# A change to a kernel

A Trainium2 kernel in raw Bass. Each change is traced through the code before it is run; then its result is given, and at the end why.

## The inputs

From the reference program:

~~~python
kernel_name = 'mk_conv_preact_d4_conv_nchw256_r2_007c32'
~~~

The reference program's inputs, by name, type and shape:

~~~text
x: float32 [2, 128, 48, 48]
L0_conv_pw_w: float32 [128, 128]
L0_conv_off_w: float32 [18, 128]
L0_conv_off_b: float32 [18]
L0_conv_dw_w: float32 [128, 3, 3]
L1_conv_w1: float32 [32, 128]
L1_conv_b1: float32 [32]
L1_conv_gamma: float32 [32]
L1_conv_beta: float32 [32]
L1_conv_w2: float32 [6272, 32]
L1_conv_b2: float32 [6272]
L2_conv_w_om: float32 [27, 128, 3, 3]
L2_conv_b_om: float32 [27]
L2_conv_w_dc: float32 [128, 128, 3, 3]
L2_conv_b_dc: float32 [128]
L3_conv_Wq: float32 [128, 128]
L3_conv_Wk: float32 [128, 128]
L3_conv_Wv: float32 [128, 128]
L3_conv_Wo: float32 [128, 128]
~~~

## The kernel

This version passes the check below. Parts that the changes do not touch are left out, as marked.

~~~python
from contextlib import ExitStack
import numpy as np
import concourse.bass as bass
from concourse import mybir
F32 = mybir.dt.float32
BF16 = mybir.dt.bfloat16
I32 = mybir.dt.int32
ALU = mybir.AluOpType
ACT = mybir.ActivationFunctionType
AX = mybir.AxisListType
B, C, H, W = 2, 128, 48, 48
S = H * W
N = B * S
GROUP = 4
ROWS = 8
CH = ROWS * W
NCH = S // CH
BANK = 512
K2 = 9
PW = 50
# ... lines 21 to 30 left out
RO = 32
# ... lines 32 to 39 left out
RP = 3 * RED
WQ = 4
HEADS, HD = 8, 16
NH = B * HEADS
KT = S // 128
QC = CH
# ... lines 46 to 57 stand in the diff
    def link(self, ins):
        self.count += 1
        ins.then_inc(self.sem, 1)
        self.eng.wait_ge(self.sem, self.base + self.count)
def semaphores(ctx, nc, prefix, names):
    return {n: ctx.enter_context(nc.semaphore(f"{prefix}_{n}")) for n in names.split()}
GN_SEMS = "stats means var std norm gchain "
def norm_vector(nc, dve, s, t, write, stats=None, loaded=None):
    chain = Chain(dve, s["gchain"])
# ... lines 67 to 75 left out
        last = nc.vector.bn_aggr(t["mv"][:, b, :], t["bst"][:, b, 0:stats, :].rearrange("p q e -> p (q e)"))
    chain.link(last)
    chain.link(nc.vector.tensor_tensor(t["msq"][:, :], t["mv"][:, :, 0], t["mv"][:, :, 0], ALU.mult))
    nc.vector.tensor_tensor(t["mv"][:, :, 1], t["mv"][:, :, 1], t["msq"][:, :], ALU.add).then_inc(s["stats"], 1)
# ... lines 80 to 89 left out
    nc.tensor.matmul(t["ps"][:, 0, 0:2 * B], t["gavg"][:, :], t["mv"][:, :, :].rearrange("p b e -> p (b e)"),
                     start=True, stop=True).then_inc(s["means"], 1)
# ... lines 92 to 94 left out
def window(img, b, r, ky, kx):
    at = (ROWS * r + ky) * PW + kx
# ... lines 97 to 100 left out
def sampling_layer(nc, g, modulated):
    TURNS = B * TILES // SLOTS
    with ExitStack() as ctx:
        def sb(name, shape, dt=F32):
            return ctx.enter_context(nc.sbuf_tensor(f"l{2 * modulated}_{name}", shape, dt))
        s = semaphores(ctx, nc, f"l{2 * modulated}", SAMPLE_SEMS)
        t = g
        ps = g["ps"]
# ... lines 109 to 127 left out
        else:
            wk = sb("wk", [128, K2, 128])
            offw, offb = g["off_w"], g["off_b"]
            xg = sb("xg", [128, N])
# ... lines 132 to 136 left out
        with nc.Block() as block:
# ... lines 138 to 146 left out
                        pool.sem_inc(s["passed"], 1)
# ... lines 148 to 252 left out
            def _(dve):
# ... lines 254 to 305 left out
                def sum_corners(turn, slot):
                    i = turn * SLOTS + slot
                    for gr in range(GROUPS):
                        dve.wait_ge(s["first_corner"], GROUPS * i + (gr + 1))
                        for j in range(1, 4):
                            for k in range(gr * GK, (gr + 1) * GK):
                                last = nc.vector.scalar_tensor_tensor(
# ... lines 313 to 408 left out
def involution_layer(nc, g):
    with ExitStack() as ctx:
        def sb(name, shape, dt=F32):
            return ctx.enter_context(nc.sbuf_tensor(f"l1_{name}", shape, dt))
        s = semaphores(ctx, nc, "l1", INV_SEMS)
        ps = g["ps"]
        xg = sb("xg", [128, N])
# ... lines 416 to 424 left out
        first = sb("first", [RP, 2, CH], BF16)
# ... lines 426 to 429 left out
        RING = K7
        ACC = 7
        PAIRS = B * NCH // 2
        TP, RW = 2 * TAPS, 2 * K7
# ... lines 434 to 449 left out
        with nc.Block() as block:
# ... lines 451 to 508 left out
            def _(dve):
# ... lines 510 to 541 left out
                def into_x(c):
                    xt = g["x"][:, bass.ds(c * CH, CH)]
                    nc.vector.tensor_tensor(xt, ps[:, ACC, 0:CH], xt, ALU.add).then_inc(s["added"], 1)
                STEPS = {2: (take_rest, 0), 5: (third_part, 0), 8: (take_rest, 1), 11: (third_part, 1)}
                def rows(pair, b, r2, first=False, last=False):
                    for row in range(RW):
                        half, ky = divmod(row, K7)
                        if row in STEPS and not last:
                            step, h = STEPS[row]
                            step(pair * 2 + (2 + h), h)
                        for kx in range(K7):
                            if kx == kind(row - 2)[2][0]:
                                dve.wait_ge(s["acc_mm"], pair * RW + (row + 1))
                            elif kx in ADDS_READING and not (first and row < 2):
                                dve.wait_ge(s["psum"], pair * pool_adds(RW) + (pool_adds(row - 2) + ADDS_READING[kx]))
                            dve.wait_ge(s["wgt_mm"], pair * TP + (row * K7 + kx + 1))
                            src = flat[:, bass.ds(b * IN + r2 * (2 * ROWS * IW) + (half * ROWS + ky) * IW,
                                                  ROWS * IW)] \
                                .rearrange("p (r w) -> p r w", w=IW)[:, :, kx:kx + W]
                            nc.vector.tensor_tensor(
                                prod[:, row % 2, kx, :].rearrange("p (r w) -> p r w", w=W),
                                ps[:, kx, 0:CH].rearrange("p (r w) -> p r w", w=W), src, ALU.mult) \
                                .then_inc(s["products"], 1)
                        if kind(row)[1]:
                            dve.wait_ge(s["products"], pair * TP + (row * K7 + K7 - 1 + RING))
                            nc.vector.tensor_tensor(prod[:, row % 2, 5, :], prod[:, row % 2, 5, :],
                                                    prod[:, row % 2, 4, :], ALU.add).then_inc(s["dsum"], 1)
                        if row == 1 and not first:
                            dve.wait_ge(s["acc_mm"], pair * RW + 2)
                            into_x(pair * 2 - 1)
                        if row == K7 + 1:
                            dve.wait_ge(s["acc_mm"], pair * RW + (K7 + 2))
                            into_x(pair * 2)
# ... lines 575 to 584 left out
            def _(pe):
# ... lines 586 to 595 left out
                def weights(pair, row, kx):
                    tap, k = row * K7 + kx, row * K7 % TAPS + kx
                    at = bass.ds(pair * (2 * CH) + (row // K7) * CH, CH)
# ... lines 599 to 603 left out
                def add(pair, row):
                    pe.wait_ge(s["psum"], pair * pool_adds(RW) + pool_adds(row + 1))
                    pe.wait_ge(s["dsum"], pair * vector_adds(RW) + vector_adds(row + 1))
                    pe.wait_ge(s["products"], pair * TP + ((row + 1) * K7 + RING))
# ... lines 608 to 614 left out
                def rows(pair, first):
                    pe.wait_ge(s["prepared"], pair * 2 + 2)
                    for row in range(RW):
                        for kx in range(K7):
                            weights(pair, row, kx)
                            if kx == ADD_AT and not (first and row < 2):
                                add(pair, row - 2)
                rows(0, True)
                with pe.Fori(1, PAIRS) as pair:
# ... lines 624 to 632 stand in the diff
            return ctx.enter_context(nc.sbuf_tensor(f"l3_{name}", shape, dt))
        s = semaphores(ctx, nc, "l3", ATT_SEMS)
        ps = g["ps"]
        xg = sb("xg", [128, N])
        part = sb("part", [128, B, 2, 3, S], BF16)
        rest = sb("rest", [128, 2, CH])
        v_all = sb("v_all", [128, NH, KT, HD])
        v_s = sb("v_s", [128, 2, KT, 32])
# ... lines 641 to 679 stand in the diff
        with nc.Block() as block:
            @block.sync
            def _(sp):
                def store(b):
                    for side in range(2):
                        sp.wait_ge(s["split"], (2 * b + side + 1) * NCH)
                        for p in range(3):
# ... lines 687 to 724 stand in the diff
                    sp.dma_start(out[b, :, r * CH:(r + 1) * CH], g["x"][:, c * CH:(c + 1) * CH]).then_inc(s["saved"], 16)
                sp.wait_ge(s["saved"], 16 * B * NCH)
            @block.gpsimd
            def _(pool):
                chain = Chain(pool, s["pchain"])
                chain.link(nc.gpsimd.memset(v_s[:, :, :, HD:32], 0.0))
                chain.link(nc.gpsimd.memset(ks[KROWS:KROWS + MROWS, :, :], 1.0))
                chain.link(nc.gpsimd.memset(o_s[:, :], 1.0))
                chain.link(nc.gpsimd.tensor_copy(identb[:, :], g["ident"][:, :]))
                nc.gpsimd.memset(v_s[:, :, :, HD:HD + 1], 1.0).then_inc(s["const"], 1)
                for b in range(B):
                    for side in range(2):
                        for r in range(NCH):
                            n = (2 * b + side) * NCH + r
                            pool.wait_ge(s["part2"], 2 * n + 2)
# ... lines 740 to 790 stand in the diff
                norm_scalar(nc, act, s, g)
                for b in range(B):
                    for side in range(2):
                        for r in range(NCH):
                            n = (2 * b + side) * NCH + r
                            act.wait_ge(s["proj"], n + 1)
# ... lines 797 to 847 stand in the diff
                    return nc.vector.tensor_scalar(xg[:, b * S:(b + 1) * S], g["x"][:, b * S:(b + 1) * S],
                                                   mean, rstd, ALU.subtract, ALU.mult)
                norm_vector(nc, dve, s, g, write, stats=TILES)
                for b in range(B):
                    for side in range(2):
                        for r in range(NCH):
                            n = (2 * b + side) * NCH + r
                            p0, p1 = (part[:, b, side, i, r * CH:(r + 1) * CH] for i in range(2))
                            dve.wait_ge(s["part1"], n + 1)
                            if n >= 2:
                                dve.wait_ge(s["split"], n - 1)
                            nc.vector.scalar_tensor_tensor(rest[:, n % 2, :], ps[:, n % 2, 0:CH],
                                                           HD ** -0.5 if side == 0 else 1.0, p0,
# ... lines 861 to 925 stand in the diff
                norm_tensor(nc, pe, s, g)
                for b in range(B):
                    pe.wait_ge(s["norm"], b + 1)
                    for side in range(2):
                        for r in range(NCH):
                            n = (2 * b + side) * NCH + r
                            if n >= 2:
                                pe.wait_ge(s["part2"], 2 * n - 3)
                            nc.tensor.matmul(ps[:, n % 2, 0:CH], g["wqk"][:, side, :],
                                             xg[:, b * S + r * CH:b * S + (r + 1) * CH],
# ... lines 936 to 1063 stand in the diff
    ("w1", [128, RP]), ("b1", [RP, 1]), ("gamma", [RP, 1]), ("beta", [RP, 1]),
    ("w2", [WQ * RED, TAPS * C // WQ]), ("b2", [TAPS, C]),
    ("w_om", [128, K2, RO]), ("b_om", [OT * RO, 1]), ("w_dc", [128, K2, 128]), ("b_dc", [128, 1]),
    ("wqk", [128, 2, 128]), ("wv", [128, 128]), ("wo", [128, 128]),
]
FIRST = 7
def load_first(sp, g):
    for b in range(B):
        sp.dma_start(g["x"][:, b * S:(b + 1) * S], g["in_x"][b, :, :]).then_inc(g["x_loaded"][b], 16)
    for name, shape in CONSTS[:FIRST]:
        sp.dma_start(g[name][:], g["consts"][name]).then_inc(g["first_loaded"], 16)
def load_rest(sp, g):
    for name, shape in CONSTS[FIRST:]:
        sp.dma_start(g[name][:], g["consts"][name]).then_inc(g["rest_loaded"], 16)
def split_weights(nc, dve, g):
    dve.wait_ge(g["rest_loaded"], 16 * (len(CONSTS) - FIRST))
    chain = Chain(dve, g["split"])
# ... lines 1081 to 1108 left out
        g["ps"] = ctx.enter_context(nc.psum_tensor("ps", [128, 8, BANK], F32))
# ... lines 1110 to 1127 left out
def lay_out(i):
# ... lines 1129 to 1131 left out
    base = np.stack([pos[:, :, None] // W - 1 + tap // 3, pos[:, :, None] % W - 1 + tap % 3], -1)
# ... lines 1133 to 1169 left out
~~~

## The check

Each version is built for the chip and then run in the instruction-level simulator with its race detector on. The run must end, and the outputs must be finite and agree with the reference within bounds. A version can fail by a data race, a semaphore race, a deadlock, NaN or inf, wrong values, a read of memory that it has not written, or a refusal by the build. The simulator fills memory that was never written with NaN and refuses most reads of bytes that still belong to an earlier tile. The race detector takes semaphore waits and drains, with what follows from them, as order. Queue order serves between TensorE's matmuls and transposes, except in the row-tile case below; on another engine it does not order a compute instruction's write after an earlier compute instruction's read, whatever the distance. It also counts as data races, when nothing orders them, two engines on one PSUM bank and 32-partition quadrant, reads included; two matmuls from different row tiles of one tiling mode into one bank and quadrant; and two Pool instructions in which different Q7 cores both read or both write the same 16 partitions, the cores being counted from each operand's start partition. A wait on an engine's compute instruction covers its earlier compute instructions. Most reads of SBUF or PSUM bytes last written under another tensor's name are refused, padding included.

## Change 1, to the kernel above

~~~diff
--- before.py
+++ after.py
@@ -46,12 +46,23 @@
 NQC = S // QC
 CHUNKS = NH * NQC
 CT = 4
-AHEAD = CT + 1
+BATCHES = CHUNKS // CT
+V_TILES = N // 128
+WPB = KT // 2
+WINDOWS = BATCHES * WPB
+WPC = 9
+WIDES = 4
+ALL_WIDES = CHUNKS * WPC
+LEAD = (CT + 1) * WPC
+ROWS_WARM = (14, 23, 32, 41)
+ROWS_AT = (0, 3, 5, 7)
+TURN_AT = 2
+Z_AT = (0, 1, 2, 3, 4, 5, 6, 7)
+ST_RING, AB, AB_RING, AV = 3, 3, 2, 7
 Q_PARTS = (0, 0, 0, 1, 1, 2)
 K_PARTS = (0, 1, 2, 0, 1, 0)
 KROWS = len(Q_PARTS) * HD
 MROWS = 3
-ERING = 3
 class Chain:
     def __init__(self, eng, sem):
         self.eng, self.sem, self.count, self.base = eng, sem, 0, 0
@@ -624,9 +635,39 @@
                     rows(pair, False)
                 add(PAIRS, -2)
                 add(PAIRS, -1)
-ATT_SEMS = GN_SEMS + ("const proj part1 part2 split v_mm v_all stored kmax0 kmax1 key0 key1 query0 query1 query2 "
-                      "v_slot st_mm exp av_mm a_mm max negmax nsplit rows_mm rows o_sb ot_mm ochain out z_in "
-                      "zt_mm zt z_mm z_added saved pchain passed")
+ATT_SEMS = GN_SEMS + ("const proj part1 part2 split stored kmax0 kmax1 key0 key1 query0 query1 query2 "
+                      "v_slot st_full st_free ab_full ab_free av_mm negmax nsplit o_sb ochain z_in "
+                      "z_added saved pchain")
+class Entries:
+    def __init__(self):
+        self.st, self.ab = {}, {}
+        for n in range(LEAD):
+            self.ab["max", n] = len(self.ab)
+            if n < V_TILES:
+                self.st["value", n] = len(self.st)
+            if n in ROWS_WARM:
+                self.st["rows", ROWS_WARM.index(n)] = len(self.st)
+        for w in range(WINDOWS):
+            gb, at = divmod(w, WPB)
+            if at == TURN_AT and gb:
+                self.ab["turn", gb - 1] = len(self.ab)
+            if gb == BATCHES - 1 and at in Z_AT:
+                self.st["z", Z_AT.index(at)] = len(self.st)
+            for j in range(WIDES):
+                if wide_of(w, j) < ALL_WIDES:
+                    self.ab["max", wide_of(w, j)] = len(self.ab)
+                for i in (2 * j, 2 * j + 1):
+                    self.st["score", w, i] = len(self.st)
+            if gb == BATCHES - 1 and at in Z_AT:
+                self.ab["z", Z_AT.index(at)] = len(self.ab)
+            if at in ROWS_AT and gb < BATCHES - 1:
+                self.st["rows", (gb + 1) * CT + ROWS_AT.index(at)] = len(self.st)
+        self.ab["turn", BATCHES - 1] = len(self.ab)
+        for c in range(len(Z_AT), B * NCH):
+            self.st["z", c] = len(self.st)
+            self.ab["z", c] = len(self.ab)
+def wide_of(w, j):
+    return LEAD + WIDES * w + j
 def attention_layer(nc, g, out):
     with ExitStack() as ctx:
         def sb(name, shape, dt=F32):
@@ -641,39 +682,45 @@
         qs = sb("qs", [KROWS + MROWS, 3, CT * QC], BF16)
         ks = sb("ks", [KROWS + MROWS, 2, S], BF16)
         ka = sb("ka", [KROWS, 2, S], BF16)
-        e = sb("e", [128, ERING, CT, QC])
-        mx = sb("mx", [128, 2, 3, NQC])
+        e = sb("e", [128, 2, 2 * CT, QC])
+        mx = sb("mx", [128, 2, 3, 3])
         nm = sb("nm", [128, 2, 3])
         nr = sb("nr", [128, 2, 3])
         nsp = sb("nsp", [128, 2, 3, MROWS], BF16)
         identb = sb("identb", [128, 128], BF16)
         o_s = sb("o_s", [128, QC])
         rec = sb("rec", [128, 3, CT])
-        o_t = sb("o_t", [128, CT + CHUNKS, 3, HD])
         z_in = sb("z_in", [128, 2, 3, C])
         z_t = sb("z_t", [128, 2, CH])
+        o_t = xg[:, :].rearrange("p (g i d) -> p g i d", i=3, d=HD)
         stack = nc.dram_tensor("qk_parts", [2 * 3 * B * 128, S], BF16).ap()
-        ST, AB, AV, MISC = 0, 3, 6, 7
-        RING = 3
         kmax = [s["kmax0"], s["kmax1"]]
         key = [s["key0"], s["key1"]]
         query = [s["query0"], s["query1"], s["query2"]]
         KEY_LOADS = 16 * len(K_PARTS)
-        PIECES = [[(0, 0, 0, CT * QC)],
-                  [(0, CT * QC, 0, S - CT * QC), (1, 0, S - CT * QC, 2 * CT * QC - S)],
-                  [(1, 2 * CT * QC - S, 0, CT * QC)]]
-        BATCHES = len(PIECES)
-        PAIRS = NH // 2
-        UNITS = CT * KT
-        V_TILES = N // 128
-        ROWS_AT = (1, 6, 10, 15)
-        TURN_AT = 3
-        Z_AT = {5 + 2 * c: c for c in range(NCH)}
-        def z_banks(c):
-            return (AB if c < NCH else ST + c % 2), AB + 1 + c % 2
+        no = Entries()
+        def pieces(gb):
+            at = 0
+            while at < CT * QC:
+                head, q0 = divmod(gb * CT * QC + at, S)
+                n = min(CT * QC - at, S - q0)
+                yield head, q0, at, n
+                at += n
+        QUERY_LOADS = [16 * len(Q_PARTS) * len(list(pieces(gb))) for gb in range(BATCHES)]
+        def query_total(gb):
+            return sum(QUERY_LOADS[gb % 3:gb + 1:3])
+        def last_batch(head):
+            return ((head + 1) * NQC - 1) // CT
+        def last_chunk(c):
+            b, r = divmod(c, NCH)
+            return ((b + 1) * HEADS - 1) * NQC + r
+        def st_bank(n):
+            return n % ST_RING
+        def ab_bank(n):
+            return AB + 2 * (n % AB_RING)
         def gather_heads(engine, c):
             b, r = divmod(c, NCH)
-            g0 = CT + b * HEADS * NQC + r
+            g0 = b * HEADS * NQC + r
             return engine.tensor_copy(
                 z_in[:, c % 2, :, :].rearrange("p i (h d) -> p i h d", d=HD),
                 o_t[:, g0:g0 + (HEADS - 1) * NQC + 1:NQC, :, :].rearrange("p h i d -> p i h d"))
@@ -687,38 +734,38 @@
                             r0 = (side * 3 + p) * B * 128 + b * 128
                             sp.dma_start(stack[r0:r0 + 128, :], part[:, b, side, p, :]).then_inc(s["stored"], 16)
                     sp.wait_ge(s["stored"], 16 * 3 * 2 * (b + 1))
-                def keys(n, tile, slot, sem):
+                def keys(n, tile, sem):
                     for i, p in enumerate(K_PARTS):
-                        sp.dma_start(tile[HD * i:HD * (i + 1), slot, :],
-                                     stack[bass.ds(n * HD + (3 + p) * B * 128, HD), :]).then_inc(sem[slot], 16)
-                def queries(m, k):
-                    for head, q0, at, n in PIECES[k]:
+                        r0 = (3 + p) * B * 128 + n * HD
+                        sp.dma_start(tile[HD * i:HD * (i + 1), n % 2, :], stack[r0:r0 + HD, :]) \
+                            .then_inc(sem[n % 2], 16)
+                def queries(gb):
+                    for head, q0, at, n in pieces(gb):
                         for i, p in enumerate(Q_PARTS):
-                            sp.dma_start(qs[HD * i:HD * (i + 1), k, at:at + n],
-                                         stack[bass.ds(m * (2 * HD) + (head * HD + p * B * 128), HD), q0:q0 + n]) \
-                                .then_inc(query[k], 16)
+                            r0 = p * B * 128 + head * HD
+                            sp.dma_start(qs[HD * i:HD * (i + 1), gb % 3, at:at + n], stack[r0:r0 + HD, q0:q0 + n]) \
+                                .then_inc(query[gb % 3], 16)
                 store(0)
-                queries(0, 0)
-                keys(0, ka, 0, kmax)
-                queries(0, 1)
-                keys(0, ks, 0, key)
-                keys(1, ka, 1, kmax)
-                keys(1, ks, 1, key)
-                queries(0, 2)
+                queries(0)
+                keys(0, ka, kmax)
+                queries(1)
+                keys(0, ks, key)
+                keys(1, ka, kmax)
+                keys(1, ks, key)
+                queries(2)
                 store(1)
-                with sp.Fori(0, PAIRS - 1) as m:
-                    sp.wait_ge(s["a_mm"], m * (2 * NQC * KT) + NQC * KT)
-                    keys(m * 2 + 2, ka, 0, kmax)
-                    sp.wait_ge(s["st_mm"], m * (BATCHES * UNITS) + UNITS)
-                    queries(m + 1, 0)
-                    sp.wait_ge(s["a_mm"], m * (2 * NQC * KT) + 2 * NQC * KT)
-                    keys(m * 2 + 3, ka, 1, kmax)
-                    sp.wait_ge(s["st_mm"], m * (BATCHES * UNITS) + 2 * UNITS)
-                    keys(m * 2 + 2, ks, 0, key)
-                    queries(m + 1, 1)
-                    sp.wait_ge(s["st_mm"], m * (BATCHES * UNITS) + 3 * UNITS)
-                    queries(m + 1, 2)
-                    keys(m * 2 + 3, ks, 1, key)
+                for gb in range(BATCHES):
+                    for n in range(2, NH):
+                        if (NQC * (n - 1) * WPC - LEAD) // (WIDES * WPB) == gb - 1:
+                            sp.wait_ge(s["ab_full"], no.ab["max", NQC * (n - 1) * WPC - 1] + 1)
+                            keys(n, ka, kmax)
+                    if gb and gb + 2 < BATCHES:
+                        sp.wait_ge(s["st_full"], no.st["score", gb * WPB - 1, 2 * CT - 1] + 1)
+                        queries(gb + 2)
+                    for n in range(2, NH):
+                        if last_batch(n - 2) == gb - 1:
+                            sp.wait_ge(s["st_full"], no.st["score", gb * WPB - 1, 2 * CT - 1] + 1)
+                            keys(n, ks, key)
                 for c in range(B * NCH):
                     sp.wait_ge(s["z_added"], c + 1)
                     b, r = divmod(c, NCH)
@@ -740,51 +787,39 @@
                             nc.gpsimd.tensor_tensor(part[:, b, side, 2, r * CH:(r + 1) * CH], rest[:, n % 2, :],
                                                     part[:, b, side, 1, r * CH:(r + 1) * CH], ALU.subtract) \
                                 .then_inc(s["split"], 1)
-                def take_v(n, slot):
-                    nc.gpsimd.tensor_copy(
-                        v_s[:, slot, :, 0:HD],
-                        v_all[:, :, :, :].rearrange("p n t d -> p (n t d)")[:, bass.ds(n * (KT * HD), KT * HD)]
-                        .rearrange("p (t d) -> p t d", d=HD)).then_inc(s["v_slot"], 1)
-                def split_max(ga, slot):
+                pool.wait_ge(s["const"], 1)
+                def take_v(n):
+                    nc.gpsimd.tensor_copy(v_s[:, n % 2, :, 0:HD], v_all[:, n, :, :]).then_inc(s["v_slot"], 1)
+                def split_max(ga):
+                    slot = ga % 2
                     pool.wait_ge(s["negmax"], ga + 1)
-                    pool.sem_inc(s["passed"], 1)
+                    if ga >= 2:
+                        pool.wait_ge(s["st_full"], no.st["rows", ga - 2] + 1)
                     n1, n2, n3 = (nsp[:, slot, :, i] for i in range(3))
                     chain.link(nc.gpsimd.tensor_copy(n1, nm[:, slot, :]))
                     chain.link(nc.gpsimd.tensor_tensor(nr[:, slot, :], nm[:, slot, :], n1, ALU.subtract))
-                    pool.sem_inc(s["passed"], 1)
                     chain.link(nc.gpsimd.tensor_copy(n2, nr[:, slot, :]))
                     nc.gpsimd.tensor_tensor(n3, nr[:, slot, :], n2, ALU.subtract).then_inc(s["nsplit"], 1)
-                for ga in range(AHEAD):
-                    if ga >= 2:
-                        pool.wait_ge(s["rows_mm"], ga - 1)
-                    split_max(ga, ga % 2)
-                pool.wait_ge(s["v_all"], V_TILES)
-                pool.wait_ge(s["const"], 1)
-                pool.sem_inc(s["passed"], 1)
-                take_v(0, 0)
-                def pair(m, last):
-                    for k in range(BATCHES):
-                        if k == 0 or (k == 2 and not last):
-                            pool.wait_ge(s["av_mm"], m * (BATCHES * KT) + (k * KT + ERING))
-                            pool.sem_inc(s["passed"], 1)
-                            take_v(m * 2 + 1 + k // 2, 1 - k // 2)
-                        for i in range(CT):
-                            ahead = k * CT + i + AHEAD
-                            if not (last and ahead >= 2 * NQC):
-                                pool.wait_ge(s["rows_mm"], m * (2 * NQC) + (ahead - 1))
-                                split_max(m * (2 * NQC) + ahead, ahead % 2)
-                start = chain.count
-                with pool.Fori(0, PAIRS - 1) as m:
-                    chain.base = m * (3 * 2 * NQC)
-                    pair(m, False)
-                links = chain.count - start
-                assert links == 3 * 2 * NQC
-                chain.base, chain.count = 0, start + links * (PAIRS - 1)
-                pair(PAIRS - 1, True)
-                pool.wait_ge(s["out"], PAIRS * BATCHES // B + 2)
-                for c in range(NCH):
+                for ga in range(CT):
+                    split_max(ga)
+                pool.wait_ge(s["st_free"], no.st["value", V_TILES - 1] + 1)
+                take_v(0)
+                take_v(1)
+                split_max(CT)
+                for gb in range(BATCHES):
+                    for i in range(CT):
+                        ga = gb * CT + CT + 1 + i
+                        if ga < CHUNKS:
+                            split_max(ga)
+                        if i == 0:
+                            for n in range(2, NH):
+                                if last_batch(n - 2) == gb - 1:
+                                    pool.wait_ge(s["av_mm"], gb * WPB)
+                                    take_v(n)
+                for c in range(len(Z_AT)):
+                    pool.wait_ge(s["ab_free"], no.ab["turn", last_chunk(c) // CT] + 1)
                     if c >= 2:
-                        pool.wait_ge(s["zt_mm"], c - 1)
+                        pool.wait_ge(s["st_full"], no.st["z", c - 2] + 1)
                     gather_heads(nc.gpsimd, c).then_inc(s["z_in"], 1)
             @block.scalar
             def _(act):
@@ -797,51 +832,54 @@
                             nc.scalar.activation(part[:, b, side, 0, r * CH:(r + 1) * CH], ps[:, n % 2, 0:CH],
                                                  ACT.Copy, scale=HD ** -0.5 if side == 0 else 1.0) \
                                 .then_inc(s["part1"], 1)
-                def take_values(n):
+                act.wait_ge(s["const"], 1)
+                def take_value(n):
                     b, t = divmod(n, TILES)
-                    act.wait_ge(s["v_mm"], n + 1)
+                    at = no.st["value", n]
+                    act.wait_ge(s["st_full"], at + 1)
                     nc.scalar.copy(v_all[:, b * HEADS:(b + 1) * HEADS, t, :],
-                                   ps[:, ST + n % 2, 0:128].rearrange("p (h d) -> p h d", d=HD)) \
-                        .then_inc(s["v_all"], 1)
-                act.wait_ge(s["const"], 1)
-                act.sem_inc(s["exp"], RING)
-                def exp(step, kt, i):
-                    slot = kt % ERING
-                    act.wait_ge(s["st_mm"], step * CT + (i + 1))
-                    act.wait_ge(s["av_mm"], step + 1)
-                    nc.scalar.activation(e[:, slot, i, :], ps[:, ST + (kt * CT + i) % RING, 0:QC], ACT.Exp).then_inc(s["exp"], 1)
-                def rows(gr, slot, i):
-                    act.wait_ge(s["rows_mm"], gr + 1)
-                    nc.scalar.copy(qs[KROWS:KROWS + MROWS, slot, i * QC:(i + 1) * QC],
-                                   ps[KROWS:KROWS + MROWS, MISC, 0:QC]).then_inc(s["rows"], 1)
-                for ga in range(AHEAD):
-                    for n in range(ga * KT // 2, min((ga + 1) * KT // 2, V_TILES)):
-                        take_values(n)
-                    if ga:
-                        rows(ga - 1, 0, ga - 1)
-                for i in range(CT):
-                    exp(0, 0, i)
-                def pair(m, last):
-                    for k in range(BATCHES):
-                        gb = m * BATCHES + k
-                        end = last and k == BATCHES - 1
-                        for kt in range(KT):
-                            if not (end and kt == KT - 1):
-                                for i in range(CT):
-                                    exp(gb * KT + (kt + 1), kt + 1, i)
-                            if kt in ROWS_AT and not end:
-                                i = ROWS_AT.index(kt)
-                                rows(gb * CT + (CT + i), (k + 1) % BATCHES, i)
-                        act.wait_ge(s["av_mm"], gb * KT + (KT + ERING))
-                        act.wait_ge(s["ot_mm"], gb + 1)
-                        nc.scalar.copy(o_s[:, :], ps[:, AV, 0:QC]).then_inc(s["o_sb"], 1)
-                with act.Fori(0, PAIRS - 1) as m:
-                    pair(m, False)
-                pair(PAIRS - 1, True)
-                for c in range(NCH, B * NCH):
-                    act.wait_ge(s["zt_mm"], c + 1)
-                    act.wait_ge(s["z_mm"], c - 1)
-                    nc.scalar.copy(z_t[:, c % 2, :], ps[:, z_banks(c)[0], 0:CH]).then_inc(s["zt"], 1)
+                                   ps[:, st_bank(at), 0:128].rearrange("p (h d) -> p h d", d=HD)) \
+                        .then_inc(s["st_free"], 1)
+                def exp(w, i):
+                    at = no.st["score", w, i]
+                    act.wait_ge(s["st_full"], at + 1)
+                    if w >= 2:
+                        act.wait_ge(s["av_mm"], w - 1)
+                    nc.scalar.activation(e[:, w % 2, i, :], ps[:, st_bank(at), 0:QC], ACT.Exp).then_inc(s["st_free"], 1)
+                def take_rows(ga):
+                    at = no.st["rows", ga]
+                    act.wait_ge(s["st_full"], at + 1)
+                    nc.scalar.copy(qs[KROWS:KROWS + MROWS, ga // CT % 3, ga % CT * QC:(ga % CT + 1) * QC],
+                                   ps[KROWS:KROWS + MROWS, st_bank(at), 0:QC]).then_inc(s["st_free"], 1)
+                def take_sums(gb):
+                    act.wait_ge(s["av_mm"], (gb + 1) * WPB)
+                    if gb:
+                        act.wait_ge(s["ab_full"], no.ab["turn", gb - 1] + 1)
+                    nc.scalar.copy(o_s[:, :], ps[:, AV, 0:QC]).then_inc(s["o_sb"], 1)
+                def take_z(c):
+                    at = no.st["z", c]
+                    act.wait_ge(s["st_full"], at + 1)
+                    if c >= 2:
+                        act.wait_ge(s["ab_full"], no.ab["z", c - 2] + 1)
+                    nc.scalar.copy(z_t[:, c % 2, :], ps[:, st_bank(at), 0:CH]).then_inc(s["st_free"], 1)
+                for n in range(LEAD):
+                    if n < V_TILES:
+                        take_value(n)
+                    if n in ROWS_WARM:
+                        take_rows(ROWS_WARM.index(n))
+                for w in range(WINDOWS):
+                    gb, at = divmod(w, WPB)
+                    if gb == BATCHES - 1 and at in Z_AT:
+                        take_z(Z_AT.index(at))
+                    for i in range(2 * CT):
+                        exp(w, i)
+                    if at == 0 and gb:
+                        take_sums(gb - 1)
+                    if at in ROWS_AT and gb < BATCHES - 1:
+                        take_rows((gb + 1) * CT + ROWS_AT.index(at))
+                take_sums(BATCHES - 1)
+                for c in range(len(Z_AT), B * NCH):
+                    take_z(c)
             @block.vector
             def _(dve):
                 def write(b, mean, rstd):
@@ -861,65 +899,52 @@
                                                            ALU.mult, ALU.subtract).then_inc(s["part2"], 1)
                             dve.wait_ge(s["part2"], 2 * n + 1)
                             nc.vector.tensor_copy(p1, rest[:, n % 2, :]).then_inc(s["part2"], 1)
-                dve.sem_inc(s["max"], RING)
-                def reduce(ga, slot, u):
-                    dve.wait_ge(s["a_mm"], ga * KT + (u + 1))
-                    nc.vector.tensor_reduce(mx[:, slot, u // NQC, u % NQC:u % NQC + 1],
-                                            ps[:, AB + u % RING, 0:CH], AX.X, ALU.max).then_inc(s["max"], 1)
-                    if u == KT - 1:
-                        dve.wait_ge(s["max"], ga * KT + (KT + RING))
-                        nc.vector.tensor_reduce(nm[:, slot, :], mx[:, slot, :, :], AX.X, ALU.max, negate=True) \
+                def reduce(n):
+                    ga, u = divmod(n, WPC)
+                    at = no.ab["max", n]
+                    if u == 0 and ga >= 2:
+                        dve.wait_ge(s["nsplit"], ga - 1)
+                    dve.wait_ge(s["ab_full"], at + 1)
+                    nc.vector.tensor_reduce(mx[:, ga % 2, u // 3, u % 3:u % 3 + 1],
+                                            ps[:, ab_bank(at):ab_bank(at) + 2, 0:CH], AX.XY, ALU.max) \
+                        .then_inc(s["ab_free"], 1)
+                    if u == WPC - 1:
+                        dve.wait_ge(s["ab_free"], at + 1)
+                        nc.vector.tensor_reduce(nm[:, ga % 2, :], mx[:, ga % 2, :, :], AX.X, ALU.max, negate=True) \
                             .then_inc(s["negmax"], 1)
-                for ga in range(AHEAD):
-                    if ga >= 2:
-                        dve.wait_ge(s["nsplit"], ga - 1)
-                    for u in range(KT):
-                        reduce(ga, ga % 2, u)
-                def normalise(at):
-                    dve.wait_ge(s["ot_mm"], at + 1)
-                    sums = ps[:, MISC, 0:3 * 128].rearrange("p (t i d) -> p t i d", t=3, d=32)
+                def normalise(gb):
+                    at = no.ab["turn", gb]
+                    dve.wait_ge(s["ab_full"], at + 1)
+                    sums = ps[:, ab_bank(at), 0:3 * 128].rearrange("p (t i d) -> p t i d", t=3, d=32)
                     nc.vector.reciprocal(rec[:, :, :], sums[:, :, :, HD]).then_inc(s["ochain"], 1)
-                    dve.wait_ge(s["ochain"], at + 1)
-                    size = CT * 3 * HD
+                    dve.wait_ge(s["ochain"], gb + 1)
                     nc.vector.tensor_tensor(
-                        o_t[:, :, :, :].rearrange("p g t d -> p (g t d)")[:, bass.ds(at * size, size)]
-                        .rearrange("p (i t d) -> p t i d", t=3, d=HD),
+                        o_t[:, gb * CT:(gb + 1) * CT, :, :].rearrange("p i t d -> p t i d"),
                         sums[:, :, :, 0:HD], rec[:, :, :].unsqueeze(3).to_broadcast([128, 3, CT, HD]), ALU.mult) \
-                        .then_inc(s["out"], 1)
-                def pair(m, last):
-                    for k in range(BATCHES):
-                        for kt in range(KT):
-                            for i in range(CT):
-                                ahead, u = divmod(k * UNITS + kt * CT + i, KT)
-                                ahead += AHEAD
-                                if not (last and ahead >= 2 * NQC):
-                                    if u == 2:
-                                        dve.wait_ge(s["nsplit"], m * (2 * NQC) + (ahead - 1))
-                                    reduce(m * (2 * NQC) + ahead, ahead % 2, u)
-                                if kt == TURN_AT + 1 and i == 0:
-                                    normalise(m * BATCHES + k)
-                            if last and k == BATCHES - 1:
-                                if kt in Z_AT:
-                                    c = Z_AT[kt]
-                                    dve.wait_ge(s["zt_mm"], c + 1)
-                                    nc.vector.tensor_copy(z_t[:, c % 2, :], ps[:, z_banks(c)[0], 0:CH]) \
-                                        .then_inc(s["zt"], 1)
-                                if kt - 1 in Z_AT:
-                                    add_z(Z_AT[kt - 1])
+                        .then_inc(s["ab_free"], 1)
                 def add_z(c):
-                    dve.wait_ge(s["z_mm"], c + 1)
+                    at = no.ab["z", c]
+                    dve.wait_ge(s["ab_full"], at + 1)
                     xt = g["x"][:, c * CH:(c + 1) * CH]
-                    nc.vector.tensor_tensor(xt, ps[:, z_banks(c)[1], 0:CH], xt, ALU.add).then_inc(s["z_added"], 1)
-                with dve.Fori(0, PAIRS - 1) as m:
-                    pair(m, False)
-                pair(PAIRS - 1, True)
-                normalise(PAIRS * BATCHES)
-                dve.wait_ge(s["out"], PAIRS * BATCHES + 2)
-                for c in range(NCH, B * NCH + 2):
+                    nc.vector.tensor_tensor(xt, ps[:, ab_bank(at), 0:CH], xt, ALU.add).then_inc(s["ab_free"], 1)
+                for n in range(LEAD):
+                    reduce(n)
+                for w in range(WINDOWS):
+                    gb, at = divmod(w, WPB)
+                    if at == TURN_AT and gb:
+                        normalise(gb - 1)
+                    for j in range(WIDES):
+                        if wide_of(w, j) < ALL_WIDES:
+                            reduce(wide_of(w, j))
+                    if gb == BATCHES - 1 and at in Z_AT:
+                        add_z(Z_AT.index(at))
+                normalise(BATCHES - 1)
+                dve.wait_ge(s["ab_free"], no.ab["turn", BATCHES - 1] + 1)
+                for c in range(len(Z_AT), B * NCH + 2):
                     if c < B * NCH:
-                        dve.wait_ge(s["zt_mm"], c - 1)
+                        dve.wait_ge(s["st_full"], no.st["z", c - 2] + 1)
                         gather_heads(nc.vector, c).then_inc(s["z_in"], 1)
-                    if c >= NCH + 2:
+                    if c >= len(Z_AT) + 2:
                         add_z(c - 2)
             @block.tensor
             def _(pe):
@@ -936,128 +961,116 @@
                                              start=True, stop=True).then_inc(s["proj"], 1)
                 pe.wait_ge(s["part2"], 2 * 2 * B * NCH)
                 pe.wait_ge(s["const"], 1)
-                pe.sem_inc(s["av_mm"], ERING)
-                def scores(m, step, chunk, kt):
-                    i = chunk % CT
-                    if chunk % NQC == 0 and kt == 0:
-                        pe.wait_ge(key[chunk // NQC % 2], m * KEY_LOADS + (chunk // NQC // 2 + 1) * KEY_LOADS)
-                    pe.wait_ge(s["exp"], step * CT + (i + 1))
-                    nc.tensor.matmul(ps[:, ST + (kt * CT + i) % RING, 0:QC], ks[:, chunk // NQC % 2, kt * 128:(kt + 1) * 128],
-                                     qs[:, chunk // CT % BATCHES, i * QC:(i + 1) * QC], start=True, stop=True) \
-                        .then_inc(s["st_mm"], 1)
-                def by_query(m, chunk, u):
-                    if chunk % CT == 0 and u == 0:
-                        turn, slot = divmod(chunk // CT, BATCHES)
-                        loads = 16 * len(Q_PARTS) * len(PIECES[slot])
-                        pe.wait_ge(query[slot], m * loads + (turn + 1) * loads)
-                    if chunk % NQC == 0 and u == 0:
-                        pe.wait_ge(kmax[chunk // NQC % 2], m * KEY_LOADS + (chunk // NQC // 2 + 1) * KEY_LOADS)
-                    pe.wait_ge(s["max"], m * (2 * NQC * KT) + (chunk * KT + u + 1))
-                    q0 = chunk % CT * QC + (u // NQC) * 128
-                    nc.tensor.matmul(ps[:, AB + u % RING, 0:CH], qs[0:KROWS, chunk // CT % BATCHES, q0:q0 + 128],
-                                     ka[:, chunk // NQC % 2, (u % NQC) * CH:(u % NQC + 1) * CH],
-                                     start=True, stop=True).then_inc(s["a_mm"], 1)
-                def rows(gr, slot):
-                    pe.wait_ge(s["nsplit"], gr + 1)
+                def enter_st(at):
+                    if at >= ST_RING:
+                        pe.wait_ge(s["st_free"], at - ST_RING + 1)
+                    return st_bank(at)
+                def enter_ab(at):
+                    if at >= AB_RING:
+                        pe.wait_ge(s["ab_free"], at - AB_RING + 1)
+                    return ab_bank(at)
+                def score(w, i):
+                    gb, at = divmod(w, WPB)
+                    kt, j = 2 * at + i // CT, i % CT
+                    head, first = divmod(gb * CT + j, NQC)
+                    if i < CT and at == 0 and (first == 0 or j == 0):
+                        pe.wait_ge(key[head % 2], (head // 2 + 1) * KEY_LOADS)
+                    if i == 0 and at == 0:
+                        pe.wait_ge(s["st_free"], no.st["rows", gb * CT + CT - 1] + 1)
+                    bank = enter_st(no.st["score", w, i])
+                    nc.tensor.matmul(ps[:, bank, 0:QC], ks[:, head % 2, kt * 128:(kt + 1) * 128],
+                                     qs[:, gb % 3, j * QC:(j + 1) * QC], start=True, stop=True) \
+                        .then_inc(s["st_full"], 1)
+                def by_query(n):
+                    ga, u = divmod(n, WPC)
+                    head = ga // NQC
+                    if u == 0 and ga % CT == 0:
+                        pe.wait_ge(query[ga // CT % 3], query_total(ga // CT))
+                    if u == 0 and ga % NQC == 0:
+                        pe.wait_ge(kmax[head % 2], (head // 2 + 1) * KEY_LOADS)
+                    bank = enter_ab(no.ab["max", n])
+                    q0 = ga % CT * QC + u // 3 * 128
+                    for h in range(2):
+                        k0 = (u % 3 * 2 + h) * CH
+                        last = nc.tensor.matmul(ps[:, bank + h, 0:CH], qs[0:KROWS, ga // CT % 3, q0:q0 + 128],
+                                                ka[:, head % 2, k0:k0 + CH], start=True, stop=True)
+                    last.then_inc(s["ab_full"], 1)
+                def rows(ga):
+                    pe.wait_ge(s["nsplit"], ga + 1)
+                    bank = enter_st(no.st["rows", ga])
                     for i in range(3):
-                        last = nc.tensor.matmul(ps[KROWS:KROWS + MROWS, MISC, i * 128:(i + 1) * 128],
-                                                nsp[:, slot, i, :], identb[:, :], start=True, stop=True,
+                        last = nc.tensor.matmul(ps[KROWS:KROWS + MROWS, bank, i * 128:(i + 1) * 128],
+                                                nsp[:, ga % 2, i, :], identb[:, :], start=True, stop=True,
                                                 tile_position=(0, KROWS))
-                    last.then_inc(s["rows_mm"], 1)
+                    last.then_inc(s["st_full"], 1)
+                def weigh(w):
+                    gb, at = divmod(w, WPB)
+                    pe.wait_ge(s["st_free"], no.st["score", w, 2 * CT - 1] + 1)
+                    if at == 0:
+                        if gb:
+                            pe.wait_ge(s["o_sb"], gb)
+                        pe.wait_ge(s["v_slot"], (gb * CT + CT - 1) // NQC + 1)
+                    for h in range(2):
+                        for i in range(CT):
+                            last = nc.tensor.matmul(ps[32 * i:32 * i + 32, AV, 0:QC],
+                                                    v_s[:, (gb * CT + i) // NQC % 2, 2 * at + h, :],
+                                                    e[:, w % 2, h * CT + i, :],
+                                                    start=(at == 0 and h == 0), stop=(at == WPB - 1 and h == 1),
+                                                    tile_position=(0, 32 * i))
+                    last.then_inc(s["av_mm"], 1)
                 def turn_sums(gb):
+                    pe.wait_ge(s["o_sb"], gb + 1)
+                    bank = enter_ab(no.ab["turn", gb])
                     for i in range(3):
-                        last = nc.tensor.transpose(ps[:, MISC, i * 128:(i + 1) * 128], o_s[:, i * 128:(i + 1) * 128],
+                        last = nc.tensor.transpose(ps[:, bank, i * 128:(i + 1) * 128], o_s[:, i * 128:(i + 1) * 128],
                                                    g["ident"][:, :])
-                    last.then_inc(s["ot_mm"], 1)
-                def values(n):
-                    if n >= 2:
-                        pe.wait_ge(s["v_all"], n - 1)
-                    nc.tensor.matmul(ps[:, ST + n % 2, 0:128], xg[:, n * 128:(n + 1) * 128], g["wv"][:, :],
-                                     start=True, stop=True).then_inc(s["v_mm"], 1)
-                for ga in range(AHEAD):
-                    for u in range(KT):
-                        by_query(0, ga, u)
-                        if u % 2 and ga * KT + u < 2 * V_TILES:
-                            values((ga * KT + u) // 2)
-                    if ga:
-                        if ga >= 2:
-                            pe.wait_ge(s["rows"], ga - 1)
-                        rows(ga - 1, (ga - 1) % 2)
-                pe.wait_ge(s["rows"], CT)
-                pe.wait_ge(s["v_all"], V_TILES)
-                for i in range(CT):
-                    scores(0, 0, i, 0)
-                def pair(m, last):
-                    for k in range(BATCHES):
-                        gb = m * BATCHES + k
-                        end = last and k == BATCHES - 1
-                        if k < 2:
-                            pe.wait_ge(s["v_slot"], m * 2 + (k + 1))
-                        for kt in range(KT):
-                            if kt == KT - 1 and not end:
-                                pe.wait_ge(s["rows"], gb * CT + 2 * CT)
-                            for i in range(CT):
-                                ahead, u = divmod(k * UNITS + kt * CT + i, KT)
-                                if not (last and ahead + AHEAD >= 2 * NQC):
-                                    by_query(m, ahead + AHEAD, u)
-                                if kt + 1 < KT:
-                                    scores(m, gb * KT + (kt + 1), k * CT + i, kt + 1)
-                                elif not end:
-                                    scores(m, gb * KT + KT, (k + 1) * CT + i, 0)
-                            pe.wait_ge(s["exp"], gb * UNITS + (CT * (kt + 1) + RING))
-                            if kt == 0:
-                                pe.wait_ge(s["o_sb"], gb + 1)
-                            for i in range(CT):
-                                last_mm = nc.tensor.matmul(
-                                    ps[32 * i:32 * i + 32, AV, 0:QC], v_s[:, (k * CT + i) // NQC, kt, :],
-                                    e[:, kt % ERING, i, :],
-                                    start=(kt == 0), stop=(kt == KT - 1), tile_position=(0, 32 * i))
-                            last_mm.then_inc(s["av_mm"], 1)
-                            if kt in ROWS_AT and not end:
-                                i = ROWS_AT.index(kt)
-                                pe.wait_ge(s["rows"], gb * CT + (CT + i))
-                                pe.wait_ge(s["out"], gb + (kt > TURN_AT) + 1)
-                                rows(gb * CT + (CT + i), (CT + i) % 2)
-                            if kt == TURN_AT:
-                                if not end:
-                                    pe.wait_ge(s["rows"], gb * CT + (CT + 1))
-                                turn_sums(gb)
-                            if end:
-                                if kt - 1 in Z_AT:
-                                    project(Z_AT[kt - 1])
-                                if kt in Z_AT:
-                                    turn_heads(Z_AT[kt])
+                    last.then_inc(s["ab_full"], 1)
+                def value(n):
+                    bank = enter_st(no.st["value", n])
+                    nc.tensor.matmul(ps[:, bank, 0:128], xg[:, n * 128:(n + 1) * 128], g["wv"][:, :],
+                                     start=True, stop=True).then_inc(s["st_full"], 1)
                 def turn_heads(c):
                     pe.wait_ge(s["z_in"], c + 1)
-                    if c == 0:
-                        pe.wait_ge(s["max"], CHUNKS * KT + RING)
-                    elif c <= NCH:
-                        pe.wait_ge(s["zt"], c)
-                    else:
-                        pe.wait_ge(s["zt"], c - 1)
+                    bank = enter_st(no.st["z", c])
                     for i in range(3):
-                        last = nc.tensor.transpose(ps[:, z_banks(c)[0], i * 128:(i + 1) * 128], z_in[:, c % 2, i, :],
+                        last = nc.tensor.transpose(ps[:, bank, i * 128:(i + 1) * 128], z_in[:, c % 2, i, :],
                                                    g["ident"][:, :])
-                    last.then_inc(s["zt_mm"], 1)
+                    last.then_inc(s["st_full"], 1)
                 def project(c):
-                    pe.wait_ge(s["zt"], c + 1)
-                    if c >= 2:
-                        pe.wait_ge(s["z_added"], c - 1)
-                    nc.tensor.matmul(ps[:, z_banks(c)[1], 0:CH], g["wo"][:, :], z_t[:, c % 2, :],
-                                     start=True, stop=True).then_inc(s["z_mm"], 1)
-                pe.sem_inc(s["o_sb"], 1)
-                pe.sem_inc(s["out"], 1)
-                with pe.Fori(0, PAIRS - 1) as m:
-                    pair(m, False)
-                pair(PAIRS - 1, True)
-                pe.wait_ge(s["o_sb"], PAIRS * BATCHES + 1)
-                pe.wait_ge(s["out"], PAIRS * BATCHES + 1)
-                turn_sums(PAIRS * BATCHES)
-                turn_heads(NCH)
-                for c in range(NCH, B * NCH):
-                    if c + 1 < B * NCH:
-                        turn_heads(c + 1)
-                    project(c)
+                    pe.wait_ge(s["st_free"], no.st["z", c] + 1)
+                    bank = enter_ab(no.ab["z", c])
+                    nc.tensor.matmul(ps[:, bank, 0:CH], g["wo"][:, :], z_t[:, c % 2, :],
+                                     start=True, stop=True).then_inc(s["ab_full"], 1)
+                for n in range(LEAD):
+                    by_query(n)
+                    if n < V_TILES:
+                        value(n)
+                    if n in ROWS_WARM:
+                        rows(ROWS_WARM.index(n))
+                for w in range(WINDOWS):
+                    gb, at = divmod(w, WPB)
+                    if at == TURN_AT and gb:
+                        turn_sums(gb - 1)
+                    if gb == BATCHES - 1 and at in Z_AT:
+                        turn_heads(Z_AT.index(at))
+                    for j in range(WIDES):
+                        if wide_of(w, j) < ALL_WIDES:
+                            by_query(wide_of(w, j))
+                        score(w, 2 * j)
+                        score(w, 2 * j + 1)
+                    if gb == BATCHES - 1 and at in Z_AT:
+                        project(Z_AT.index(at))
+                    if w:
+                        weigh(w - 1)
+                    if at in ROWS_AT and gb < BATCHES - 1:
+                        rows((gb + 1) * CT + ROWS_AT.index(at))
+                weigh(WINDOWS - 1)
+                turn_sums(BATCHES - 1)
+                for c in range(len(Z_AT), B * NCH + 1):
+                    if c < B * NCH:
+                        turn_heads(c)
+                    if c > len(Z_AT):
+                        project(c - 1)
 CONSTS = [
     ("ident", [128, 128]), ("gavg", [128, 128]), ("base", [128, TILES * 2 * K2]),
     ("pw", [128, 128]), ("off_w", [128, 1, RO]), ("off_b", [OT * RO, 1]), ("dw", [128, K2]),
~~~

### Trace

1. Hunks in the diff's order.
- Constants: new windows, leads, rings and AV=7. From the printed sizes, S=2304, N=4608, CH=QC=384, NCH=NQC=6, KT=18, NH=16, CHUNKS=96, BATCHES=24, V_TILES=36, WPB=9, WINDOWS=216, ALL_WIDES=864 and LEAD=45.
- `ATT_SEMS`: per-kind semaphores replaced by st_full/st_free and ab_full/ab_free; z_added kept. `Entries` numbers the ring entries.
- Buffers: `e` is [128,2,8,384], `mx` is [128,2,3,3], and `o_t` is a view of `xg`. ST uses banks 0-2, AB uses pairs 3-4 and 5-6, AV uses bank 7.
- SP: static loops for keys and queries; the final store loop is untouched.
- Pool: static split_max, take_v and gathers for c=0..7.
- ACT: value, exp, rows and z copies, with st_free increments, and the sums copy, with o_sb.
- DVE: two-bank reduces, normalise and add_z, with ab_free increments.
- PE: enter_st/enter_ab, wide queries, windows and the tail.

2. Entry numbering against issue order. Does each engine follow the same order? In the lead, PE does `by_query(n)`, `value(n)`, then `rows`; `Entries` adds max, value and rows in that order, and ACT takes value then rows. At w=11 (gb=1, at=2), the AB order is turn 0, then maxes 89..92. PE does `turn_sums(0)` then the queries, and DVE does `normalise(0)` then the reduces. At w=207 (gb=23, at=0), z 0 enters ST before the scores and AB after them. `turn_heads` and `project` match, as do `take_z` and `add_z`. Wide 45+4w+j reaches 864 late and is skipped alike by PE, DVE and `Entries`. The orders agree.

3. Ring reuse. `enter_st(at)` waits for st_free at-2, and `enter_ab(at)` for ab_free at-1, before the third (ST) or second (AB) following entry returns to that bank or pair. AB entry 2 waits for one free, the release of entry 0 in banks 3-4. ST entry 3 waits for one free, the release of entry 0 in bank 0. Every reduce's bank read carries ab_free. The small `nm` reduce carries negmax and reads `mx` after `dve.wait_ge(s["ab_free"], at + 1)`. Bank conflicts close on these waits.

4. Lead dependencies. Rows 0 come after n=14, and chunk 0's maxima are n=0..8; rows 3 come after n=41, with maxima 27..35. At window 3, rows 5 need maxima 45..53, issued by window 2. Pool needs st_free through value 35 before `split_max(4)`; those entries need only rows 0..2, whose splits Pool did earlier. No cycle there.

5. `e` and the sums. `exp(2, i)` waits av_mm>=1, from `weigh(0)`, which PE issues in window 1. PE's scores of window 2 can stall on those exps without needing `weigh(1)`. At w=9, ACT runs its eight exps and then waits av_mm>=9; `weigh(8)` follows window 9's scores. `weigh(9)` then waits o_sb>=1. The next overwrite of `o_s` waits for the preceding turn's ab_full. These close.

6. `o_t` over `xg`: is xg still being read when it is overwritten? The last `value(35)` is in the lead, and `normalise(0)` waits for ab_full of turn 0, issued later on PE in window 11. The Trainium skill on TensorE states that MATMULs complete in program order, so that wait covers the value reads. Size is 96*3*16=4608, equal to N. Pool's gather c=0 waits for ab_free of turn 10 (last chunk 42); c=7 uses chunk 91, turn 22. DVE's gather from c=8 waits for turn 23. The view keeps the xg name. Closed.

7. Reloads. SP at gb=1 reloads `ka` for head 2 after max 53 and `queries(3)` after the last score of window 8. Chunk 12 starts at max 108, window 15. `ks` for head 2 loads at gb=2 after window 17's scores, before window 27. At the end, head 15's `ka` loads at gb=20 after max 755. `take_v(2)` waits av_mm>=18, and `weigh(27)` waits v_slot>=3. No cycle and no early overwrite.

8. z_in handover. Pool increments z_in for c=0..7, DVE for c=8..11. DVE first passes `normalise(23)`, whose PE turn follows `turn_heads(7)`, which waited z_in>=8. Pool's increments are thus all met before DVE's first. Slot reuse has `no.st["z", c - 2]`. Closed.

9. Space and legality. `e` grows from 18432 to 24576 bytes per partition, while the old `o_t` of 100*48*4=19200 bytes is gone, so use falls. Each matmul half writes 384 fp32, inside one 512-value bank; the XY reduce reads PSUM from DVE, which may read PSUM. Pool operands remain in SBUF. No refusal is visible.

10. Final output wait. SP keeps `sp.wait_ge(s["z_added"], c + 1)` before each of the 12 output DMAs. Who raises z_added? The old line was `ALU.add).then_inc(s["z_added"], 1)`. The new `add_z` ends `nc.vector.tensor_tensor(xt, ps[:, ab_bank(at), 0:CH], xt, ALU.add).then_inc(s["ab_free"], 1)`. The increment was replaced rather than accompanied. Is another increment printed? In the new attention code, Pool's signals are const, split, v_slot, nsplit, z_in and its chain. ACT's are part1, st_free and o_sb. DVE's are part2, ab_free, negmax, ochain and z_in. PE's are proj, st_full, ab_full and av_mm. SP's are stored, the key and query loads, and saved. No z_added among them.

11. Could a left-out line supply it? The attention bodies are covered by the printed lines and the diff from the layer's start through the PE tail. Only the norm helpers called from it have unprinted parts; they precede the attention work and take the GN names. The semaphore is opened here under prefix l3, so no earlier layer's signal applies. At c=0, SP therefore waits for z_added>=1 with the value at 0. DVE runs through add_z(11) and ends; nothing wakes SP, no output DMA is issued, and saved never reaches 192.

12. Weighing. Rings, reloads and the xg overlay close on printed waits, so no race or wrong read is found ahead of the end. The missing z_added increment is certain on every schedule and stops SP at its first store wait. The forecast is a hang.

Verdict before the run: it deadlocks (chance of passing: 3 in 100).

### Result

The version deadlocked.

~~~text
DeadlockException: Deadlock detected!
simulate(): machine quiescent with 5 timeline(s) still parked — deadlock:
  The program has branches, so an instruction said to be still to come may never run.
  Core 0: SP is stuck at I-7186 (DMACopy, kernel.py:772): l3_z_added (Sem236) is 0 and must be >= 1. Nothing found on this core adds to it.
  Core 0: DVE is stuck at I-25017 (EventSemaphore, just after kernel.py:929): barrier_Pool_Activation_PE_DVE_SP_release (Sem97) is 0 and must be >= 1. PL I-25022 (EventSemaphore) would add 4, but comes 1 instruction after I-25021, where PL is stuck.
  Core 0: PL is stuck at I-25021 (EventSemaphore, just after kernel.py:724): barrier_Pool_Activation_PE_DVE_SP_gather (Sem96) is 3 and must be >= 4. SP I-25018 (Drain, just after kernel.py:772) would add 1, but comes 13 instructions after I-7186, where SP is stuck.
  Core 0: PE is stuck at I-25015 (EventSemaphore, just after kernel.py:1042): barrier_Pool_Activation_PE_DVE_SP_release (Sem97) is 0 and must be >= 1. PL I-25022 (EventSemaphore) would add 4, but comes 1 instruction after I-25021, where PL is stuck.
  Core 0: ACT is stuck at I-25013 (EventSemaphore, just after kernel.py:864): barrier_Pool_Activation_PE_DVE_SP_release (Sem97) is 0 and must be >= 1. PL I-25022 (EventSemaphore) would add 4, but comes 1 instruction after I-25021, where PL is stuck.
~~~

## Trying a fix

Step 10 found it: `add_z` now increments only `s["ab_free"]`, so `l3_z_added` stays at 0 when SP needs 1 for the first store at I-7186. The other four engines are parked at the block's closing barrier, behind SP. SP must wait on `no.ab["z", c]` instead.

~~~diff
--- before.py
+++ after.py
@@ -768,5 +768,5 @@
                             keys(n, ks, key)
                 for c in range(B * NCH):
-                    sp.wait_ge(s["z_added"], c + 1)
+                    sp.wait_ge(s["ab_free"], no.ab["z", c] + 1)
                     b, r = divmod(c, NCH)
                     sp.dma_start(out[b, :, r * CH:(r + 1) * CH], g["x"][:, c * CH:(c + 1) * CH]).then_inc(s["saved"], 16)
~~~

DVE alone raises `ab_free`, once per entry and in the order of `Entries`, so count `no.ab["z", c] + 1` is reached exactly when `add_z(c)` has completed. The last z entry makes it 864 + 24 + 12 = 900. Later increments follow the counted ones on DVE, so the wait has no semaphore race. `z_added` becomes an idle name, harmless. The remaining risk is a race or wrong values that the deadlock hid; the `rec`, `z_t` and `z_in` reuses appear closed. Chance of passing: 90 in 100.

The patched version passed the check.

The run confirms that the missing producer was the fault and that no other fault stopped the check; the patched version was not run on a chip. The patch cures it: SP waits for the completion of `add_z(c)`, as the old `z_added` wait did, with no added order. "SP must wait on `no.ab["z", c]`" is too strong: a DVE wait on `ab_free` in `add_z`, followed by a `sem_inc` of `z_added`, would also serve. `z_added` stays as an unused name.

## Why change 1 failed

The rule is that a wait needs an increment that reaches its value; it comes from the code and the message. Before the change, the sum in `add_z` raised the semaphore that SP's store loop waited on. A chip would be harmed too: the Trainium skill's page on debugging hangs lists unsatisfiable semaphore waits as a cause of kernel hangs (not run).

The trace in hindsight. The forecast was right. Step 10 decided it, with its engine-by-engine list of increments, and step 11 carried it to SP's first store. Step 11 argues past the unprinted norm helpers from their semaphore names; "Nothing found on this core adds to it" settles that doubt. The ring, reload and z_in orders of steps 2 to 8 are borne out in the simulator by the patched version, which keeps those lines.

To carry over. When a change folds per-purpose semaphores into shared ring counters, list every wait that remains, including those in lines left untouched on other engines, and find an increment for each one.
